# A change to a kernel

A Trainium2 kernel in raw Bass. Each change is traced through the code before it is run; then its result is given, and at the end why.

## The inputs

From the reference program:

~~~python
kernel_name = 'mk_sandwich_d1_jaxref_r4_7f2b18'
~~~

The reference program's inputs, by name, type and shape:

~~~text
L0_attn_x: float32 [16, 1024, 256]
L0_attn_w_qkv: float32 [256, 768]
L0_attn_w_proj: float32 [256, 256]
L0_ffn_W_base: float32 [256, 256]
L0_ffn_b_base: float32 [256]
L0_ffn_Wd1: float32 [8, 256, 64]
L0_ffn_bd1: float32 [8, 64]
L0_ffn_Wd2: float32 [8, 64, 256]
L0_ffn_bd2: float32 [8, 256]
L0_ffn_Wa_down: float32 [8, 256, 64]
L0_ffn_ba_down: float32 [8, 64]
L0_ffn_Wa_up: float32 [8, 64, 256]
L0_ffn_ba_up: float32 [8, 256]
~~~

## The kernel

This version passes the check below. Parts that the changes do not touch are left out, as marked.

~~~python
from contextlib import ExitStack
import concourse.bass as bass
from concourse import mybir
F32 = mybir.dt.float32
F16 = mybir.dt.float16
U32 = mybir.dt.uint32
ALU = mybir.AluOpType
ACT = mybir.ActivationFunctionType
AX = mybir.AxisListType
class Signal:
    def __init__(self, sem, per_batch, unit=1):
        self.sem, self.per_batch, self.unit = sem, per_batch, unit
    def at(self, batch, events):
        return (batch * self.per_batch + events) * self.unit
def first(batch):
    return isinstance(batch, int) and batch == 0
def sandwich_kernel(nc, x, w_qkv, w_proj, W_base, b_base, Wd1, bd1, Wd2, bd2, Wa_down, ba_down, Wa_up, ba_up, out):
    B, N, C = x.shape
    P = 128
    T = N // P
    KC = C // P
    HEADS, M = 16, 64
# ... lines 23 to 25 left out
    NE, _, HID = Wd1.shape
    EP = NE // 2
    EH = NE * HID
    HALF = N // 2
# ... lines 30 to 41 left out
    with ctx:
        def sb(name, shape, dt=F32):
            return ctx.enter_context(nc.sbuf_tensor(name, shape, dt))
# ... lines 45 to 47 left out
        ident = sb("ident", [P, P], F16)
# ... lines 49 to 64 left out
        wqkv = sb("wqkv", [P, 2, KC, 3 * C], F16)
# ... lines 66 to 116 left out
        X = sb("X", [P, PAIRS, XA])
        T1 = sb("T1", [P, PAIRS, XA])
        K2Tc = T1[:, :, :].rearrange("p a n -> p (a n)")[:, 0:PAIRS * M].rearrange("p (a m) -> p a m", a=PAIRS)
        G7 = sb("G7", [P, PAIRS, M])
        Bc = sb("Bc", [P, PAIRS, M])
        Wt = sb("Wt", [P, 2, P])
        u325 = sb("u325", [P, PAIRS, D])
        Z = sb("Z", [P, 3, PAIRS, D])
        Yblk = sb("Yblk", [P, PAIRS, HD2])
        dmaxb = Wt[0:PAIRS, 0, :].rearrange("p (j m) -> p j m", j=2)
        x16 = sb("x16", [P, T, 2, C], F16)
        x2T = sb("x2T", [P, T, 2, KC, P], F16)
        H = sb("H", [P, 2, T, EH], F16)
        xsum = sb("xsum", [P, KC])
        acc = sb("acc", [P, EP])
        accx = sb("accx", [P, EP, 2])
        x2c = sb("x2c", [P, 2, T])
        x2col = sb("x2col", [P, 2])
        negl = sb("negl", [1, NE])
        top8 = sb("top8", [1, 8])
        idx8 = sb("idx8", [1, 8], U32)
        dsel = sb("dsel", [P, 2, KC, HID], F16)
        usel = sb("usel", [HID + 1, C])
        bsel = sb("bsel", [HID, 1])
        hid = sb("hid", [HID + 1, N])
        ringA = [ctx.enter_context(nc.psum_tensor(f"ringA{i}", [P, 512], F32)) for i in range(3)]
        ringF = [ctx.enter_context(nc.psum_tensor(f"ringF{i}", [P, 512], F32)) for i in range(2)]
        NS = [ctx.enter_context(nc.psum_tensor(f"NS{i}", [P, 512], F32)) for i in range(2)]
# ... lines 145 to 153 stand in the diff
        USES_A += [("s1", k) for k in range(8)] + [("ss", 1)] + [("s1", k) for k in range(8, 16)]
        USES_A += [("pr", 0), ("pr", 1), ("pl", 0), ("pr", 2), ("pr", 3)]
        AHEAD = ("pl",)
        USES_F = ([("xs", 0)] + [("h", k) for k in range(T)] + [("gr", k) for k in range(EP)] + [("ls", 0)]
                  + [("dn", k) for k in range(2)] + [("ff", k) for k in range(4)])
        USES_F += [("pad", 0)] * (len(USES_F) % 2)
        USES_A += [("pad", 0)] * (-len(USES_A) % 3)
        kinds = {}
        for kind, k in USES_A + USES_F + [("sv", 3), ("ss", 3)]:
            kinds[kind] = max(kinds.get(kind, 0), k + 1)
        full = {kind: sig("full_" + kind, n) for kind, n in kinds.items()}
        freed = {kind: sig("freed_" + kind, n) for kind, n in kinds.items()}
        def bank(kind, k):
            if (kind, k) in USES_A:
                return ringA[USES_A.index((kind, k)) % 3]
            if kind == "sv":
                return (NS[0], NS[1], NS[0], KV)[k]
            if kind == "ss" and k != 1:
                return (KV, None, KV, NS[1])[k]
            return ringF[USES_F.index((kind, k)) % 2]
        def last_reader(b, kind, k):
            uses, n = (USES_A, 3) if (kind, k) in USES_A else (USES_F, 2)
            at = uses.index((kind, k))
            if kind in AHEAD:
                b = b - 1
            if at < n:
                b, at = b - 1, max(u for u in range(len(uses)) if u % n == at) + n
            last = isinstance(b, int) and b == B - 1
# ... lines 182 to 204 left out
        xt_in = sig("x_transposed", 2, 16)
# ... lines 206 to 240 left out
        x2hi = sig("x2hi", 2)
# ... lines 242 to 297 left out
        def _(sp):
# ... lines 299 to 313 left out
            def first_transposes():
                for g in range(2):
                    sp.wait_ge(xlo.sem, xlo.at(0, g + 1))
                    sp.dma_start_transpose(xT[:, 4 * g:4 * g + 4, :, :, :].rearrange("p t a k n -> p (t a k) n"),
                                           xin16[:, 4 * g:4 * g + 4, :].rearrange("p t c -> p (t c)")).then_inc(xt_in.sem, 16)
# ... lines 319 to 324 left out
            def residual(b):
                if not first(b):
# ... lines 327 to 335 left out
            def transposes(b):
                if not first(b):
                    sp.wait_ge(full["pk"].sem, full["pk"].at(b - 1, 8))
                    sp.sem_inc(s_apart, 1)
                    sp.wait_ge(full["pv"].sem, full["pv"].at(b - 1, 4))
                    sp.sem_inc(s_apart, 1)
                for g in range(2):
                    sp.wait_ge(xlo.sem, xlo.at(b, g + 1))
                    sp.sem_inc(s_apart, 1)
                    sp.dma_start_transpose(xT[:, 4 * g:4 * g + 4, :, :, :].rearrange("p t a k n -> p (t a k) n"),
                                           xin16[:, 4 * g:4 * g + 4, :].rearrange("p t c -> p (t c)")).then_inc(xt_in.sem, 16)
# ... lines 347 to 355 left out
            def fold_rows3(b):
                sp.wait_ge(freed["f3"].sem, freed["f3"].at(b, 1))
# ... lines 358 to 360 left out
            def body(b, more):
                if more:
                    sp.wait_ge(full["pl"].sem, full["pl"].at(b, 1))
                    sp.sem_inc(s_apart, 1)
                    sp.wait_ge(xt_in.sem, xt_in.at(b, 2))
                    sp.sem_inc(s_apart, 1)
                    sp.dma_start(xin[:, :, :], tok(x[b + 1, :, :])).then_inc(x_in.sem, 16)
                for j in range(4):
                    if j == 2:
                        if not first(b):
# ... lines 371 to 374 left out
                    sp.wait_ge(freed["pk"].sem, freed["pk"].at(b, 2 * j + 2))
                    sp.sem_inc(s_apart, 1)
                    S = KS if j < 2 else QS
                    for q in range(4):
                        if j == 2 and q == 2 and not first(b):
# ... lines 380 to 388 left out
                if not first(b):
# ... lines 390 to 393 left out
            for b in range(2, B - 1):
                body(b, True)
            body(B - 1, False)
            transposes2(B - 1)
            store(B - 1)
            sp.wait_ge(y_out.sem, y_out.at(B - 1, 1))
        @block.gpsimd
        def _(pool):
# ... lines 402 to 479 left out
            def norm1(b):
                inverse_std(b, 0, eps_ln)
                for g in range(2):
# ... lines 483 to 487 left out
                    else:
                        if not first(b):
# ... lines 490 to 503 left out
            def values16(b):
                for k in range(4):
                    rows = slice(2 * k, 2 * k + 2)
                    pool.wait_ge(freed["pv"].sem, freed["pv"].at(b, k + 1))
                    pool.sem_inc(s_apart, 1)
                    if k == 0 and not first(b):
# ... lines 510 to 524 left out
            def norm2(b):
                inverse_std(b, 2, eps_ln)
                if not first(b):
# ... lines 528 to 531 left out
                for g in range(2):
                    pool.wait_ge(x2hi.sem, x2hi.at(b, g + 1))
# ... lines 534 to 545 left out
            def body(b, more):
                if not first(b):
# ... lines 548 to 552 left out
                if first(b):
# ... lines 554 to 561 left out
            for b in range(2, B - 1):
                body(b, True)
            body(B - 1, False)
            norm2(B - 1)
            ffn_residual(B - 1)
        @block.scalar
        def _(act):
# ... lines 569 to 581 left out
            def staged(b, js):
                for j in js:
                    if j >= 2:
                        act.wait_ge(stk[j - 2].sem, stk[j - 2].at(b, 12))
                    for h in range(2):
                        k = 2 * j + h
                        A(stage[:, j % 2, 0, h * HALF:(h + 1) * HALF], take(b, "pk", k)[:, :], ACT.Copy)\
                            .then_inc(pk_hi.sem, 1)
# ... lines 590 to 606 left out
            def values(b, ks):
                for k in ks:
                    A(V[:, 2 * k:2 * k + 2, :, :], take(b, "pv", k)[:, :].rearrange("p (t a d) -> p t a d", t=2, a=PAIRS),
                      ACT.Copy).then_inc(freed["pv"].sem, 1)
# ... lines 611 to 613 left out
            def kernel2_transposed(b):
                act.wait_ge(k2t_full.sem, k2t_full.at(b, 2))
                for q in range(2):
                    A(K2Tc[:, 4 * q:4 * q + 4, :], NS[0][:, 4 * M * q:4 * M * (q + 1)].rearrange("p (a m) -> p a m", a=4), ACT.Copy)\
                        .then_inc(k2t_blk.sem, 1)
            def fold_rows3(b):
                A(F3T[:, :], take(b, "f3", 0)[0:2 * PAIRS, :].bitcast(F16)[:, 0:P], ACT.Copy).then_inc(freed["f3"].sem, 1)
            def fold_rows1(b):
                A(F1T, take(b, "f1", 0)[0:4 * PAIRS, :].bitcast(F16), ACT.Copy).then_inc(freed["f1"].sem, 1)
            def exp3(b, k):
# ... lines 624 to 630 left out
                elif k == 0 and not first(b):
# ... lines 632 to 641 left out
            def ns_copy(b, k):
                for q in range(2):
                    act.wait_ge(ns_b.sem, ns_b.at(b, 2 * k + q + 1))
                    A(T1[:, 4 * q:4 * q + 4, :], NS[q][:, 0:4 * XA].rearrange("p (a n) -> p a n", a=4), ACT.Copy)\
# ... lines 646 to 650 left out
            def halves2(b, groups):
                if not first(b):
                    act.wait_ge(full["gr"].sem, full["gr"].at(b - 1, EP))
                for g in groups:
                    act.wait_ge(xn2.sem, xn2.at(b, 4 * g + 4))
                    A(x16[:, 4 * g:4 * g + 4, 0, :], yout[:, 4 * g:4 * g + 4, :], ACT.Copy).then_inc(x2hi.sem, 1)
# ... lines 657 to 664 left out
                    A(hid[0:HID, k * HALF:(k + 1) * HALF], take(b, "dn", k)[0:HID, :], ACT.Relu,
                      scale=scale_w[0:HID, 3:4], bias=bsel[:, 0:1]).then_inc(freed["dn"].sem, 1)
            def ffn_out(b, k):
                A(yout[:, 2 * k:2 * k + 2, :], take(b, "ff", k)[:, :].rearrange("p (t c) -> p t c", t=2), ACT.Copy)\
                    .then_inc(freed["ff"].sem, 1)
            def ffn_reduction():
                act.wait_ge(s_set.sem, DVE_FFN_SCALES)
                act.wait_ge(s_setp.sem, POOL_CONSTS)
                for e in range(2):
                    rows = slice(e * HID, (e + 1) * HID)
                    for q in range(EP):
                        ins = A(rcol[rows, q:q + 1], ringF[1][rows, q * NE + 2 * q + e:q * NE + 2 * q + e + 1], ACT.Copy)
                ins.then_inc(s_red.sem, 1)
                for e in range(2):
                    rows = slice(e * HID, (e + 1) * HID)
                    blocks = ringF[0][rows, :].rearrange("p (q n) -> p q n", q=EP)[:, :, e * HID:(e + 1) * HID]
                    A(R2[rows, :, e * HID:(e + 1) * HID], blocks, ACT.Identity, scale=hid_sc[rows, 0:1])
                    A(R2[rows, :, P + C + e * HID:P + C + (e + 1) * HID], blocks, ACT.Identity, scale=hid_sc[rows, 3:4])
                act.wait_ge(s_red.sem, 1)
                A(rcol[:, :], rcol[:, :], ACT.Identity, scale=hid_sc[:, 2:3]).then_inc(s_red.sem, 1)
                act.wait_ge(s_red.sem, 2)
                for q in range(EP):
                    ins = A(R2[:, q, P:P + C], f_w2[:, q, :], ACT.Identity, scale=hid_sc[:, 1:2], bias=rcol[:, q:q + 1])
                ins.then_inc(s_red.sem, 1)
            def body(b, more):
                ffn = not first(b)
                staged(b, (0, 1))
                landmarks(b)
# ... lines 693 to 704 stand in the diff
                fold_rows3(b)
                kernel2_exp(b)
                if ffn:
                    for t in (1, 2, 3):
                        hidden(b - 1, t)
                for k in range(16):
                    exp3(b, k)
                    if k == 6:
                        kernel2_transposed(b)
                    if ffn and k in (1, 3, 5, 7):
                        hidden(b - 1, 4 + k // 2)
                fold_rows1(b)
                for k in range(5):
                    ns_copy(b, k)
                    if ffn and k == 4:
                        adapter(b - 1)
                    if first(b) and k == 0:
                        act.wait_ge(s_setpe.sem, 1)
                        for c in range(KC):
                            A(f_w2T[:, c, :, :], ringF[c][:, :].rearrange("p (q n) -> p q n", q=EP), ACT.Copy).then_inc(s_w2t.sem, 1)
                    if 1 <= k < 4:
                        exp1(b, 2 * k - 2)
                        exp1(b, 2 * k - 1)
                    if k == 3:
                        exp1(b, 6)
                        exp1(b, 7)
                    if more and 1 <= k < 3:
                        halves1(b + 1, (k - 1,))
# ... lines 733 to 735 left out
                if first(b):
# ... lines 737 to 747 left out
            for b in range(2, B - 1):
                body(b, True)
            body(B - 1, False)
            halves2(B - 1, (0, 1))
            sums2(B - 1)
            for t in range(T):
                hidden(B - 1, t)
            adapter(B - 1)
            for k in range(4):
                ffn_out(B - 1, k)
        @block.tensor
        def _(pe):
            MM = nc.tensor.matmul
            TR = nc.tensor.transpose
            made = [0]
            def ffn_weights(part):
# ... lines 764 to 770 left out
                elif part == 1:
                    pe.wait_ge(s_w2t.sem, 2)
                    for k in range(KC):
                        MM(ringF[0][:, :], onesm, f_d1[:, k, :], start=k == 0, stop=False)
                    MM(ringF[0][:, :], neg1, f_b1, start=False, stop=True)
# ... lines 776 to 778 left out
                    for k in range(KC):
                        MM(ringF[1][:, C:2 * C], onesm, f_base[:, k, :], start=k == 0, stop=k == KC - 1)
                    for e in range(NE):
                        for k in range(KC):
                            ins = MM(ringF[1][0:HID, 32 + e:33 + e], f_dn[:, k, e * HID:(e + 1) * HID], onesf[:, 0:1],
                                     start=k == 0, stop=k == KC - 1)
                    ins.then_inc(s_setpe.sem, 1)
                elif part == 2:
                    pe.wait_ge(s_set.sem, DVE_FFN_SUMS)
                    for q in range(EP):
                        for k in range(KC):
                            MM(ringF[0][:, q * P:(q + 1) * P], f_w2T[:, k, q, :], f_w2T[:, k, q, :], start=k == 0, stop=k == KC - 1)
                    for q in range(EP):
                        for k in range(KC):
                            MM(ringF[1][:, q * NE:(q + 1) * NE], f_w2T[:, k, q, :], b2T[:, k, :], start=k == 0, stop=k == KC - 1)
                    pe.wait_ge(s_set.sem, DVE_FFN_MAX)
                    TR(ringF[1][0:4, P:2 * P], amax[:, 0:4], identf[:, :])
                    for k in range(KC):
                        ins = MM(ringF[1][0:1, 64:64 + NE], onesf[:, 0:1], b2s[:, k, :], start=k == 0, stop=k == KC - 1)
                    ins.then_inc(s_setpe.sem, 1)
                elif part == 3:
                    pe.wait_ge(s_set.sem, DVE_FFN_ROWS)
                    MM(ringF[1][:, 80:84], mxb, identf[0:4, 0:4], start=True, stop=True).then_inc(s_setpe.sem, 1)
            pe.wait_ge(s_set.sem, DVE_QKV_MAX)
            TR(ringF[0][0:4, 0:P], amax[:, 0:4], identf[:, :]).then_inc(s_qkvpe.sem, 1)
            pe.wait_ge(s_set.sem, DVE_QKV_ROWS)
            MM(ringF[1][:, 80:84], mxb, identf[0:4, 0:4], start=True, stop=True).then_inc(s_qkvpe.sem, 1)
            PASSES = ((0, 0), (1, 0), (0, 1))
            def three(dst, left, right):
                n = 0
                for k in range(KC):
                    for a, c in PASSES:
                        ins = MM(dst, left(a, k), right(c, k), start=n == 0, stop=n == 3 * KC - 1)
                        n += 1
                return ins
            def done(ins, kind):
                ins.then_inc(full[kind].sem, 1)
            def get(b, kind, k):
                reader, batch, events = last_reader(b, kind, k)
# ... lines 818 to 823 stand in the diff
                ps = get(b, "pl", 0)
                for k in range(KC):
                    for t in range(T):
                        for h in range(2):
                            ins = MM(ps[:, k * M + 8 * t:k * M + 8 * t + 8],
                                     xin16[:, t, h * C + k * P:h * C + (k + 1) * P], pool16[:, :],
                                     start=h == 0, stop=h == 1)
                done(ins, "pl")
            def landmark_stacks(b):
                pe.wait_ge(freed["kl"].sem, freed["kl"].at(b, 1))
                for k in range(2):
                    ps = get(b, "lk", k)
                    for i in range(2):
                        q = 2 * k + i
                        for a, part in enumerate((0, 0, 1)):
                            ins = MM(ps[32 * a:32 * a + 32, i * 2 * P:(i + 1) * 2 * P], ident[:, 32 * q:32 * q + 32],
                                     LB[:, 0, part, :, :].rearrange("p g n -> p (g n)"), start=True, stop=True)
                    done(ins, "lk")
                ps = get(b, "lk", 2)
                for q in range(4):
                    for a, part in enumerate((0, 1, 0)):
                        ins = MM(ps[32 * a:32 * a + 32, q * P:(q + 1) * P], ident[:, 32 * q:32 * q + 32],
                                 LC[:, part, :, :].rearrange("p g m -> p (g m)"), start=True, stop=True)
                done(ins, "lk")
                pe.wait_ge(freed["ql"].sem, freed["ql"].at(b, 1))
                for k in range(2):
                    ps = get(b, "lq", k)
                    for i in range(2):
                        q = 2 * k + i
                        for a, part in enumerate((0, 0, 1)):
                            ins = MM(ps[32 * a:32 * a + 32, i * 2 * P:(i + 1) * 2 * P], ident[:, 32 * q:32 * q + 32],
                                     LB[:, 1, part, :, :].rearrange("p g n -> p (g n)"), start=True, stop=True)
                    done(ins, "lq")
            def tokens(b, ks):
                for k in ks:
                    j, h = k // 2, k % 2
                    c0 = (C if j < 2 else 0) + (j % 2) * P
                    ps = get(b, "pk", k)
                    if k == 0 and first(b):
                        pe.wait_ge(freed["pl"].sem, freed["pl"].at(0, 1))
                    done(three(ps[:, :], lambda a, kc: wqkv[:, a, kc, c0:c0 + P],
                               lambda a, kc: xT[:, 4 * h:4 * h + 4, a, kc, :]), "pk")
            def values(b, ks):
                for k in ks:
                    ps = get(b, "pv", k)
                    for i in range(2):
                        t = 2 * k + i
                        ins = three(ps[:, i * C:(i + 1) * C], lambda a, kc: xT[:, t, a, kc, :],
# ... lines 872 to 877 stand in the diff
                for kind, c0 in (("kl", C), ("ql", 0)):
                    ps = get(b, kind, 0)
                    for g in range(2):
                        ins = three(ps[:, g * M:(g + 1) * M], lambda a, kc: wqkv[:, a, kc, c0 + g * P:c0 + (g + 1) * P],
                                    lambda a, kc: xlT[:, a, kc, :])
                    done(ins, kind)
                values(b, (0, 1))
                landmark_stacks(b)
            def kernel2_scores(b):
                pe.wait_ge(freed["lk"].sem, freed["lk"].at(b, 3))
                pe.wait_ge(freed["lq"].sem, freed["lq"].at(b, 2))
                if not first(b):
                    pe.wait_ge(th_done.sem, th_done.at(b - 1, 3))
                for p in range(PAIRS):
                    ins = MM(NS[0][:, p * M:(p + 1) * M], QlB[0:96, p, :], KlC[0:96, p, :], start=True, stop=True)
                ins.then_inc(s2_full.sem, 1)
            def halves(dst, left, right, p):
                for e in range(2):
                    r = slice(e * M, (e + 1) * M)
                    ins = MM(dst[r, :], left[r, p, :], right(r, e, p), start=True, stop=True)
                return ins
            def kernel2_transpose(b):
                pe.wait_ge(k2.sem, k2.at(b, 5))
                if not first(b):
                    pe.wait_ge(th_done.sem, th_done.at(b - 1, 4))
                for q in range(2):
                    for i in range(4):
                        ins = halves(NS[0][:, (4 * q + i) * M:(4 * q + i + 1) * M], K2c,
# ... lines 906 to 910 left out
            def first_iterate(b):
                pe.wait_ge(dm.sem, dm.at(b, 3))
                MM(KV[:, DM + P:DM + P + PAIRS], Wt[0:PAIRS, 0, :], identf[0:PAIRS, 0:PAIRS],
                   start=True, stop=True).then_inc(cb_full.sem, 1)
                pe.wait_ge(k2t_blk.sem, k2t_blk.at(b, 2))
                for p in range(PAIRS):
                    ins = halves(NS[0][:, p * M:(p + 1) * M], K2Tc, lambda r, e, p: K2Tc[r, p, :], p)
                ins.then_inc(a0_full.sem, 1)
            def maxima3(b, k):
                p, h = k // 2, k % 2
                if k == 0:
                    pe.wait_ge(stk[0].sem, stk[0].at(b, 12))
                if p == 4:
                    pe.wait_ge(stk[1].sem, stk[1].at(b, 12))
                ps = get(b, "m3", k)
                done(MM(ps[:, :], QlB[0:96, p, :], KS[0:96, p, h * HALF:(h + 1) * HALF], start=True, stop=True), "m3")
            def maxima1(b, k):
# ... lines 928 to 931 left out
                for i in range(4):
                    p = 4 * h + i
                    ins = MM(ps[:, i * P:(i + 1) * P], QS[0:96, p, t * P:(t + 1) * P], KlB[0:96, p, :], start=True, stop=True)
                done(ins, "m1")
            def fold3_transpose(b):
                pe.wait_ge(m3_step.sem, m3_step.at(b, 4))
                done(TR(get(b, "f3", 0)[0:2 * PAIRS, :].bitcast(F16)[:, 0:P], F3[:, :, :].rearrange("p a j -> p (a j)"),
                        ident[:, :]), "f3")
            def fold1_transpose(b):
                pe.wait_ge(m1_step.sem, m1_step.at(b, 3))
                ps = get(b, "f1", 0)[0:4 * PAIRS, :].bitcast(F16)
                for t in range(T):
                    ins = TR(ps[:, t * P:(t + 1) * P], F1[:, t, :, :].rearrange("p a j -> p (a j)"), ident[:, :])
                done(ins, "f1")
            def scores3(b, k):
# ... lines 947 to 951 left out
                for j in range(GP):
                    p = g * GP + j
                    ins = MM(ps[:, j * P:(j + 1) * P], KS[0:rows, p, t * P:(t + 1) * P], QlB[0:rows, p, :], start=True, stop=True)
                done(ins, "s3")
            def sum_values(b, k):
                g, t = k // T, k % T
                pe.wait_ge(e_lo.sem, e_lo.at(b, k + 1))
                if k == 0:
                    pe.wait_ge(v16.sem, v16.at(b, 6))
                    if not first(b):
                        pe.wait_ge(w_done.sem, w_done.at(b - 1, 4))
                acc_bank = (KV, NS[1])[g]
                for j in range(GP):
                    p = g * GP + j
                    cols = slice(j * P, (j + 1) * P)
                    MM(acc_bank[:, j * VW:(j + 1) * VW], E16[:, k % 4, 0, cols], V16[:, t, p, 0:VW], start=t == 0 and j == 0,
                       stop=False, skip_group_check=True)
                    ins = MM(acc_bank[:, j * VW + HD2:(j + 1) * VW], E16[:, k % 4, 1, cols], V16[:, t, p, HD2:VW], start=False,
                             stop=t == T - 1, skip_group_check=True)
                ins.then_inc(kv_full.sem, 1)
            def scores1(b, k):
# ... lines 973 to 976 left out
                done(MM(ps[:, :], KlB[:, p, :], QS[:, p, h * HALF:(h + 1) * HALF], start=True, stop=True), "s1")
            def ns_first(b, k):
# ... lines 979 to 982 left out
                for q in range(2):
                    if k:
                        pe.wait_ge(ns_x.sem, ns_x.at(b, 2 * k - 1 + q))
                    for p in range(4 * q, 4 * q + 4):
                        ins = halves(NS[q][:, (p % 4) * XA:(p % 4 + 1) * XA], X[:, :, 0:M], lambda r, e, p: X[r, p, :], p)
                    ins.then_inc(ns_full.sem, 1)
            def ns_second(b, k):
                for q in range(2):
                    pe.wait_ge(ns_t.sem, ns_t.at(b, 2 * k + q + 1))
                    for p in range(4 * q, 4 * q + 4):
                        ins = halves(NS[q][:, (p % 4) * XA:(p % 4 + 1) * XA], Bc, lambda r, e, p: T1[r, p, :], p)
                    ins.then_inc(ns_full.sem, 1)
            def thin(b, i, with_ffn):
# ... lines 996 to 1000 left out
                for p in range(PAIRS):
                    ins = halves(NS[i % 2][:, p * D:(p + 1) * D], left,
# ... lines 1003 to 1006 left out
            def tiled(dst, left, i):
                for j in range(GP):
                    ins = MM(dst[32 * j:32 * j + 32, :], left(j), E[:, (GP * i + j) % ESLOTS, :], start=True, stop=True)
                return ins
            def sum_exponentials(b, i):
                pe.wait_ge(freed["s1"].sem, freed["s1"].at(b, GP * (i + 1)))
                if i == 2:
                    pe.wait_ge(freed["ss"].sem, freed["ss"].at(b, 1))
                if i == 3:
                    pe.wait_ge(freed["sv"].sem, freed["sv"].at(b, 2))
                done(tiled(bank("ss", i), lambda j: sel32[:, :], i), "ss")
            def attend(b, i):
# ... lines 1019 to 1022 left out
                if i == 3:
                    pe.wait_ge(freed["ss"].sem, freed["ss"].at(b, 3))
                done(tiled(bank("sv", i), lambda j: Yblk[:, (i % 2) * GP + j, :], i), "sv")
            def output_projection(b, ks):
                for k in ks:
# ... lines 1028 to 1030 left out
                    for i in range(2):
                        t = 2 * k + i
                        for kc in range(KC):
                            ins = MM(ps[:, i * C:(i + 1) * C], svT[:, kc, t * P:(t + 1) * P], wproj[:, kc, :],
                                     start=kc == 0, stop=kc == KC - 1)
                    done(ins, "pr")
            def channel_sums(b):
                pe.wait_ge(x2hi.sem, x2hi.at(b, 2))
                pe.wait_ge(x2lo.sem, x2lo.at(b, 2))
                ps = get(b, "xs", 0)
                for k in range(KC):
                    n = 0
                    for t in range(T):
                        for part in range(2):
                            ins = MM(ps[:, k:k + 1], x16[:, t, part, k * P:(k + 1) * P], ones16[:, 0:1],
# ... lines 1046 to 1048 left out
            def hidden(b, t):
                if first(b) and t == 0:
# ... lines 1051 to 1055 left out
                for kc in range(KC):
                    for a, c in PASSES:
                        ins = MM(ps[:, :], x2T[:, t, a, kc, :], wd1[:, c, kc, :], start=n == 0, stop=n == 5)
                        n += 1
                done(ins, "h")
            def gram(b, q, tiles):
# ... lines 1062 to 1065 left out
                for t in tiles:
                    first, last = t == 0, t == T - 1
                    for i, (a, dst, src) in enumerate((
# ... lines 1069 to 1071 left out
                        ins = MM(dst, H[:, a, t, own], src, start=first and i == 0, stop=last and i >= 3, skip_group_check=True)
                if T - 1 in tiles:
                    done(ins, "gr")
            def losses(b):
# ... lines 1076 to 1078 left out
                MM(ps[0:1, 0:NE], onesf[:, 0:1], accx[:, :, :].rearrange("p q e -> p (q e)"), start=True, stop=False)
                for k in range(KC):
                    ins = MM(ps[0:1, 0:NE], xsum[:, k:k + 1], m2b2T[:, k, :], start=False, stop=k == KC - 1)
                done(ins, "ls")
            def adapter(b):
                pe.wait_ge(sel.sem, sel.at(b, 3))
                for k in range(2):
                    ps = get(b, "dn", k)
                    done(three(ps[0:HID, :], lambda a, kc: dsel[:, a, kc, :],
                               lambda a, kc: x2T[:, 4 * k:4 * k + 4, a, kc, :]), "dn")
            def ffn_bank(b, k):
                if k:
                    get(b, "ff", k)
                else:
                    pe.wait_ge(freed["dn"].sem, freed["dn"].at(b, 2))
            def ffn_part(b, k, i, part):
                t = 2 * k + i
                reg = bank("ff", k)[:, i * C:(i + 1) * C]
                for n in range(2 * part, 2 * part + 2):
                    kc, (a, c) = n // 3, PASSES[n % 3]
                    if n < 3 * KC:
                        MM(reg, x2T[:, t, a, kc, :], wbase[:, c, kc, :], start=n == 0, stop=False)
                    elif n == 3 * KC:
                        ins = MM(reg, hid[:, t * P:(t + 1) * P], usel[:, :], start=False, stop=True)
                        if i == 1:
                            done(ins, "ff")
            def ffn(b, k):
                ffn_bank(b, k)
                for i in range(2):
                    for part in range(4):
                        ffn_part(b, k, i, part)
            def body(b, more):
                ffn_too = not first(b)
# ... lines 1112 to 1138 stand in the diff
                        hidden(b - 1, 4 + k // 2)
                    if k == 10:
                        denominator_rows(b)
                    if k == 12:
                        first_iterate(b)
                sum_values(b, 13)
                if ffn_too:
                    gram(b - 1, 0, range(0, T // 2))
                for k in range(14, 16):
                    sum_values(b, k)
                fold1_transpose(b)
                if ffn_too:
                    gram(b - 1, 0, range(T // 2, T))
                for k in range(5):
                    ns_first(b, k)
                    if first(b):
                        ffn_weights(k)
                    if ffn_too and k < 3:
                        gram(b - 1, k + 1, range(0, T // 2))
                    elif ffn_too and k == 3:
                        losses(b - 1)
                    elif ffn_too:
                        adapter(b - 1)
                    if 1 <= k < 4:
                        scores1(b, 2 * k - 2)
                        scores1(b, 2 * k - 1)
                    ns_second(b, k)
                    if k == 3:
# ... lines 1167 to 1171 left out
                    if ffn_too and k == 4:
                        ffn(b - 1, 0)
                for i in range(4):
                    thin(b, i, ffn_too and i > 0)
                    if i == 0:
                        sum_exponentials(b, 1)
                attend(b, 0)
                for k in range(8, 11):
                    scores1(b, k)
                attend(b, 1)
                for k in range(11, 14):
                    scores1(b, k)
                sum_exponentials(b, 2)
                for k in range(14, 16):
                    scores1(b, k)
                attend(b, 2)
                sum_exponentials(b, 3)
                output_projection(b, (0, 1))
                attend(b, 3)
                if more:
                    pool_tokens(b + 1)
                output_projection(b, (2, 3))
            pe.wait_ge(s_set.sem, 1)
            pool_tokens(0)
            pe.wait_ge(s_set.sem, DVE_QKV)
            pe.wait_ge(s_const.sem, 32)
            body(0, True)
            body(1, True)
# ... lines 1200 to 1206 stand in the diff
                gram(B - 1, q, range(T))
            losses(B - 1)
            adapter(B - 1)
            for k in range(4):
                ffn(B - 1, k)
        @block.vector
        def _(dve):
            V_ = nc.vector
            made = [0]
            def step(ins):
                made[0] += 1
                ins.then_inc(s_set.sem, 1)
                dve.wait_ge(s_set.sem, made[0])
            def both(ins_list):
                step(ins_list[-1])
            def token_statistics(b, i, src, ready, per, tiles):
                for t in tiles:
                    if t % per == 0:
                        dve.wait_ge(ready.sem, ready.at(b, t // per + 1))
                    V_.bn_stats(stats[:, i, t, :], src[:, t, :]).then_inc(st_done[i].sem, 1)
            def aggregate(b, i):
                dve.wait_ge(st_done[i].sem, st_done[i].at(b, T))
                dve.sem_inc(s_apart, 1)
                for t in range(T):
                    V_.bn_aggr(mv[:, i, t, :], stats[:, i, t, :]).then_inc(st_done[i].sem, 1)
            amx = lambda dst, src, ax: V_.tensor_reduce(dst, src, ax, ALU.max, apply_absolute_value=True)
            def split(src, col, hi, lo):
                step(V_.tensor_scalar(src, src, inv_w[:, col:col + 1], None, ALU.mult))
# ... lines 1235 to 1239 left out
            def scales(cols):
                step(V_.tensor_scalar(scale_w[:, cols], ringF[1][:, 80 + cols.start:80 + cols.stop], TINY, None, ALU.max))
                step(V_.tensor_scalar(scale_w[:, cols].bitcast(U32), scale_w[:, cols].bitcast(U32), 0x7F800000, None, ALU.bitwise_and))
                step(V_.reciprocal(inv_w[:, cols], scale_w[:, cols]))
            dve.wait_ge(s_setp.sem, POOL_EARLY)
            V_.reduce_sum(head_mask[:, :], hm4.rearrange("p q j -> p j q"), AX.X)
            step(V_.tensor_copy(ident[:, :], identf[:, :]))
# ... lines 1247 to 1259 left out
            split(f_qkv, 0, wqkv[:, 0, :, :], wqkv[:, 1, :, :])
# ... lines 1261 to 1311 left out
            def staged(b, ks):
                for k in ks:
                    j, h = k // 2, k % 2
                    dve.wait_ge(pk_hi.sem, pk_hi.at(b, k + 1))
                    cols = slice(h * HALF, (h + 1) * HALF)
                    V_.tensor_tensor(stage[:, j % 2, 1, cols], bank("pk", k)[:, :], stage[:, j % 2, 0, cols],
                                     ALU.subtract).then_inc(freed["pk"].sem, 1)
            def landmarks(b):
                for n, kind in enumerate(("kl", "ql")):
# ... lines 1321 to 1324 left out
                    for h in range(2):
                        cols = slice(h * M, (h + 1) * M)
                        ins = V_.scalar_tensor_tensor(out=LB[:, n, 1, :, cols], in0=ps, scalar=head_mask[:, h:h + 1],
                                                      in1=LB[:, n, 0, :, cols], op0=ALU.mult, op1=ALU.subtract)
                    ins.then_inc(freed[kind].sem, 1)
            bcast = lambda v, n: v.unsqueeze(2).to_broadcast([v.shape[0], PAIRS, n])
            def kernel2_softmax(b):
                dve.wait_ge(s2_full.sem, s2_full.at(b, 1))
                s2 = NS[0][:, :].rearrange("p (a m) -> p a m", a=PAIRS)
# ... lines 1334 to 1352 left out
            def first_iterate(b):
# ... lines 1354 to 1357 left out
                V_.tensor_tensor(X[:, :, 0:M], NS[0][:, :].rearrange("p (a m) -> p a m", a=PAIRS), bcast(cinv[:, :], M),
                                 ALU.mult).then_inc(a0_done.sem, 1)
            def maxima3(b, k):
                V_.reduce_max(mx3[:, k // 2, k % 2:k % 2 + 1], take(b, "m3", k)[:, :], AX.X).then_inc(freed["m3"].sem, 1)
            def fold3_rows(b):
                dve.wait_ge(freed["m3"].sem, freed["m3"].at(b, 16))
# ... lines 1364 to 1384 left out
            def values_take(b, g):
                dve.wait_ge(kv_full.sem, kv_full.at(b, T * (g + 1)))
                V_.tensor_copy(kvs[:, 4 * g:4 * g + 4, :], (KV, NS[1])[g][:, 0:GP * VW].rearrange("p (a n) -> p a n", a=GP))                    .then_inc(w_done.sem, 1)
# ... lines 1388 to 1408 left out
            def ns_b_blocks(b, k):
                dve.wait_ge(ns_g.sem, ns_g.at(b, k + 1))
                for q in range(2):
                    dve.wait_ge(ns_full.sem, ns_full.at(b, 4 * k + q + 1))
                    ps = NS[q][:, 0:4 * XA].rearrange("p (a n) -> p a n", a=4)
                    V_.scalar_tensor_tensor(out=Bc[:, 4 * q:4 * q + 4, :], in0=ps[:, :, 0:M], scalar=-0.25,
                                            in1=G7[:, 4 * q:4 * q + 4, :], op0=ALU.mult, op1=ALU.add).then_inc(ns_b.sem, 1)
            def ns_update(b, k):
                for q in range(2):
                    dve.wait_ge(ns_full.sem, ns_full.at(b, 4 * k + q + 3))
                    ps = NS[q][:, 0:4 * XA].rearrange("p (a n) -> p a n", a=4)
                    V_.scalar_tensor_tensor(out=X[:, 4 * q:4 * q + 4, :], in0=X[:, 4 * q:4 * q + 4, :], scalar=3.25,
                                            in1=ps, op0=ALU.mult, op1=ALU.add).then_inc(ns_x.sem, 1)
            def thin(b, i):
                dve.wait_ge(th_full.sem, th_full.at(b, i + 1))
                ps = NS[i % 2][:, 0:PAIRS * D].rearrange("p (a d) -> p a d", a=PAIRS)
# ... lines 1425 to 1435 left out
            def invert_sums(b, i, part):
                cols = slice((i // 2) * HALF + part * HALF // 2, (i // 2) * HALF + (part + 1) * HALF // 2)
                if part == 0:
                    dve.wait_ge(full["ss"].sem, full["ss"].at(b, i + 1))
                ins = V_.reciprocal(svT[:, i % 2, cols], bank("ss", i)[:, part * HALF // 2:(part + 1) * HALF // 2])
                if part:
                    ins.then_inc(freed["ss"].sem, 1)
            def attended(b, i):
                half = svT[:, i % 2, (i // 2) * HALF:(i // 2 + 1) * HALF]
                dve.wait_ge(freed["ss"].sem, freed["ss"].at(b, i + 1))
# ... lines 1446 to 1459 left out
            def gram(b, q):
                if q == 0:
                    if not first(b):
# ... lines 1463 to 1465 left out
                if first(b) and q == 0:
# ... lines 1467 to 1470 left out
                dve.wait_ge(freed["gr"].sem, freed["gr"].at(b, EP))
                dve.wait_ge(x2s.sem, x2s.at(b, 4))
                for e in range(2):
                    ins = V_.tensor_scalar(accx[:, :, e], acc[:, :], half_mask[:, e:e + 1], x2col[:, 1:2], ALU.mult, ALU.add)
                ins.then_inc(ax.sem, 1)
            def route(b):
                V_.scalar_tensor_tensor(out=negl[:, :], in0=take(b, "ls", 0)[0:1, 0:NE], scalar=-1.0, in1=b2sq[:, :],
                                        op0=ALU.mult, op1=ALU.subtract).then_inc(freed["ls"].sem, 1)
                dve.wait_ge(freed["ls"].sem, freed["ls"].at(b, 1))
                dve.sem_inc(s_apart, 1)
                V_.max(top8[:, :], negl[:, :]).then_inc(rt.sem, 1)
                dve.wait_ge(rt.sem, rt.at(b, 1))
                dve.sem_inc(s_apart, 1)
                V_.max_index(idx8[:, :], top8[:, :], negl[:, :]).then_inc(rt.sem, 1)
                dve.wait_ge(rt.sem, rt.at(b, 2))
                dve.sem_inc(s_apart, 1)
                if first(b):
                    dve.wait_ge(s_setp.sem, POOL_DONE)
                expert = V_.value_load(idx8[0:1, 0:1], min_val=0, max_val=NE - 1)
                V_.tensor_copy(dsel[:, :, :, :].rearrange("p a k h -> p (a k h)"),
                               wdown[:, bass.ds(expert, 1), :, :, :].rearrange("p e a k h -> p (e a k h)")).then_inc(sel.sem, 1)
                V_.tensor_copy(usel[:, :], wup[:, bass.ds(expert, 1), :].rearrange("p e c -> p (e c)")).then_inc(sel.sem, 1)
                V_.tensor_copy(bsel[:, :], bdownT[:, bass.ds(expert, 1)]).then_inc(sel.sem, 1)
            def body(b, more):
                ffn = not first(b)
                staged(b, range(4))
                landmarks(b)
                if ffn:
# ... lines 1499 to 1510 stand in the diff
                    for t in range(3):
                        hidden(b - 1, t)
                for k in range(16):
                    maxima1(b, k)
                    if ffn and k == 0:
                        hidden(b - 1, 3)
                    if ffn and k in (2, 4, 6, 8):
                        hidden(b - 1, 3 + k // 2)
                    if k == 2:
                        kernel2_normalise(b)
                    if more and k in (1, 3, 5, 7):
                        token_statistics(b + 1, 0, xin, x_in, T, range(k - 1, k + 1))
                    if more and k == 8:
                        aggregate(b + 1, 0)
                    if k == 8:
                        denominator_sums(b)
                    if ffn and k == 9:
                        sum_of_squares(b - 1)
                    if k == 11:
                        denominator_maxima(b)
                    if k == 13:
                        first_iterate(b)
                    if k == 14:
                        ns_linear(b, 0)
                fold1_rows(b)
                values_take(b, 1)
                values_place(b)
                for k in range(5):
# ... lines 1539 to 1542 left out
                    if k < 4:
# ... lines 1544 to 1550 left out
                        if first(b) and k == 1:
                            ffn_sums()
                        if first(b) and k == 2:
                            ffn_rows()
                        if first(b) and k == 3:
# ... lines 1556 to 1582 left out
            for b in range(2, B - 1):
                body(b, True)
            body(B - 1, False)
            attn_residual(B - 1)
            statistics(B - 1, 2, xres, x1_done, 4)
            for t in range(T):
                hidden(B - 1, t)
            sum_of_squares(B - 1)
            for q in range(EP):
                gram(B - 1, q)
            losses(B - 1)
            route(B - 1)
            statistics(B - 1, 3, yout, freed["ff"], 2)
# ... lines 1596 to 1616 left out
~~~

## The check

Each version is built for the chip and then run in the instruction-level simulator with its race detector on. The run must end, and the outputs must be finite and agree with the reference within bounds. A version can fail by a data race, a semaphore race, a deadlock, NaN or inf, wrong values, a read of memory that it has not written, or a refusal by the build. The simulator fills memory that was never written with NaN and refuses most reads of bytes that still belong to an earlier tile.

## Change 1, to the kernel above

~~~diff
--- before.py
+++ after.py
@@ -145,9 +145,8 @@
         KV = ctx.enter_context(nc.psum_tensor("KV", [P, 512], F32))
         USES_A = ([("pk", k) for k in range(4)] + [("kl", 0), ("ql", 0)] + [("pv", k) for k in range(2)]
                   + [("lk", k) for k in range(3)] + [("lq", k) for k in range(2)] + [("pk", k) for k in (4, 5)]
-                  + [("m3", k) for k in range(4)] + [("pk", 6), ("m3", 4), ("pk", 7)]
-                  + [("m3", k) for k in range(5, 9)] + [("pv", 2)] + [("m3", k) for k in range(9, 13)] + [("pv", 3)]
-                  + [("m3", k) for k in range(13, 16)] + [("f3", 0)])
+                  + [("m3", k) for k in range(4)] + [("pv", 2)] + [("m3", k) for k in range(4, 8)] + [("pv", 3), ("pk", 6)]
+                  + [("m3", 8), ("m3", 9), ("pk", 7)] + [("m3", k) for k in range(10, 16)] + [("f3", 0)])
         for k in range(16):
             USES_A += [("m1", k), ("s3", k)]
         USES_A += [("f1", 0)]
@@ -693,12 +692,12 @@
                 values(b, (0, 1))
                 landmark_stack(b)
                 staged(b, (2,))
+                values(b, (2, 3))
                 if ffn:
                     halves2(b - 1, (0,))
                 staged(b, (3,))
                 if ffn:
                     halves2(b - 1, (1,))
-                values(b, (2, 3))
                 if ffn:
                     sums2(b - 1)
                     hidden(b - 1, 0)
@@ -818,6 +817,12 @@
                 if not (isinstance(batch, int) and batch < 0):
                     pe.wait_ge(reader.sem, reader.at(batch, events))
                 return bank(kind, k)
+            def keep_warm(cols, times=1):
+                for _ in range(times):
+                    MM(NS[1][:, 0:cols], ident[:, :], wqkv[:, 0, 0, 0:cols], start=True, stop=True)
+            def stir(times):
+                for _ in range(times):
+                    MM(NS[1][:, 264:392], ident[:, :], wqkv[:, 0, 0, 0:P], start=False, stop=False, skip_group_check=True)
             def pool_tokens(b):
                 pe.wait_ge(xhi.sem, xhi.at(b, 2))
                 pe.wait_ge(xlo.sem, xlo.at(b, 2))
@@ -872,6 +877,9 @@
                                     lambda a, kc: wqkv[:, a, kc, 2 * C:3 * C])
                     done(ins, "pv")
             def project(b):
+                if first(b):
+                    pe.wait_ge(xt_in.sem, xt_in.at(0, 1))
+                    keep_warm(512, 8)
                 pe.wait_ge(xt_in.sem, xt_in.at(b, 2))
                 tokens(b, range(4))
                 pe.wait_ge(freed["pl"].sem, freed["pl"].at(b, 1))
@@ -1112,27 +1120,37 @@
                 project(b)
                 tokens(b, (4, 5))
                 kernel2_scores(b)
-                for k in range(4):
+                if not first(b):
+                    pe.wait_ge(freed["ss"].sem, freed["ss"].at(b - 1, 4))
+                for k in range(16):
+                    if k not in (0, 4, 8, 10):
+                        keep_warm(512)
                     maxima3(b, k)
-                tokens(b, (6,))
-                for k in range(4, 16):
-                    maxima3(b, k)
-                    if k == 4:
-                        tokens(b, (7,))
-                    if k in (8, 12):
-                        values(b, (k // 4,))
+                    if k in (3, 7):
+                        values(b, (k // 4 + 2,))
+                    if k in (7, 9):
+                        keep_warm(512, 2)
+                        tokens(b, (k // 2 + 3,))
                 if ffn_too:
                     channel_sums(b - 1)
                     hidden(b - 1, 0)
+                if first(b):
+                    keep_warm(512, 6)
                 fold3_transpose(b)
+                if first(b):
+                    keep_warm(512, 6)
                 if ffn_too:
                     for t in (1, 2, 3):
                         hidden(b - 1, t)
                 for k in range(16):
                     maxima1(b, k)
                     scores3(b, k)
+                    if k in (1, 2, 4):
+                        keep_warm(512)
                     if k >= 3:
                         sum_values(b, k - 3)
+                    if 11 <= k < 15:
+                        stir(2)
                     if k == 6:
                         kernel2_transpose(b)
                     if ffn_too and k in (1, 3, 5, 7):
@@ -1200,7 +1218,11 @@
             for b in range(2, B - 1):
                 body(b, True)
             body(B - 1, False)
+            pe.wait_ge(freed["ss"].sem, freed["ss"].at(B - 1, 4))
+            pe.wait_ge(x2hi.sem, x2hi.at(B - 1, 1))
+            keep_warm(512, 12)
             channel_sums(B - 1)
+            keep_warm(512, 12)
             for t in range(T):
                 hidden(B - 1, t)
             for q in range(EP):
@@ -1499,12 +1521,10 @@
                     attn_residual(b - 1)
                     statistics(b - 1, 2, xres, x1_done, 4)
                 staged(b, (4, 5))
-                for k in range(4):
+                for k in range(16):
+                    if k in (8, 10):
+                        staged(b, (k // 2 + 2,))
                     maxima3(b, k)
-                for k in range(4, 16):
-                    maxima3(b, k)
-                    if k == 4:
-                        staged(b, (6, 7))
                 fold3_rows(b)
                 kernel2_softmax(b)
                 if ffn:
~~~

### Trace

1. Hunks in order.
   - USES_A: reorders the "pk", "pv" and "m3" uses over ringA's three banks.
   - ACT body: `values(b, (2, 3))` moves up to just after `staged(b, (2,))`.
   - PE: new `keep_warm` and `stir`, both writing NS[1] and reading ident and wqkv.
   - PE `project`: a new wait on xt_in at (0, 1), then 8 `keep_warm`, first batch only.
   - PE body: new wait on freed["ss"], a merged 16-trip maxima3 loop, warm matmuls, and stirs at k 11 to 14.
   - PE tail: two new waits and 24 warm matmuls.
   - DVE body: staged 6 and 7 move to k = 8 and 10.

2. Does the ring list agree with PE issue order? The new list gives pk0-3 at 0-3, kl 4, ql 5, pv0-1 at 6-7, lk 8-10, lq 11-12, pk4-5 at 13-14, m3 0-3 at 15-18, pv2 19, m3 4-7 at 20-23, pv3 24, pk6 25, m3 8-9 at 26-27, pk7 28, m3 10-15 at 29-34, f3 35. The total is 36; the old list is 15+4+3+4+1+4+1+3+1 = 36, so later positions keep their banks. PE: k = 3 gives `values` 3//4+2 = 2; k = 7 gives `values` 3 and then `tokens` 7//2+3 = 6; k = 9 gives `tokens` 7. The two orders are identical.

3. Do the consumers follow the same order? DVE runs maxima 0-7, staged 8//2+2 = 6, maxima 8 and 9, staged 10//2+2 = 7, maxima 10-15. ACT runs pk4, pk5, pv2, pv3, pk6, pk7. Both are subsequences of the list.

4. Can these queues wait in a circle? m3 9 (use 27) waits for use 24, pv3, which ACT frees straight after staged(2). pk7 (28) waits for pk6 (25), which DVE frees at k = 8 after ACT's pk_hi for 6. ACT reaches that after `halves2(b - 1, (0,))`, whose xn2 comes from norm2(b-1), fed by the DVE statistics issued before `staged(b, (4, 5))`. `act.wait_ge(stk[j - 2].sem, ...)` for j = 3 needs stk[1], which SP feeds from tokens 2 and 3. m3 8 also needs only stk[1]. No printed edge returns to a later PE instruction. Part of the SP and Pool bodies is left out, but the printed lines give no cycle.

5. Are the warm operands legal and written? ident is [P, P] F16, and wqkv[:, 0, 0, 0:512] is in range if 3C = 768: `c0` takes two blocks of P, so C = 256. The output is 512 fp32, exactly one bank. `pe.wait_ge(s_set.sem, DVE_QKV)` comes before body(0), and the ident step precedes the wqkv split on the DVE's counted chain. Operands close.

6. Who else holds NS[1] while it is warmed? In batch 0 nothing printed uses it before ns or sum_values. For later batches its last use is ss 3, since `return (KV, None, KV, NS[1])[k]`. DVE reads it in invert_sums, and `freed["ss"]` rises at part 1. The added `freed["ss"].at(b - 1, 4)` covers that read. The preceding use, sv 1, is read before `freed["sv"].at(b, 2)`, which PE awaits before ss 3. thin's odd banks are older still. The 16-trip loop, the fold3 bursts and the tail bursts are therefore ordered; the tail has its own wait at (B-1, 4).

7. Do warm matmuls or stirs damage sum_values? g = 1 starts with sum_values(8), called at k = 11. The last warm matmul in that loop is at k = 4. At k = 11, sum_values(8) issues its start with j = 0; by the Trainium skill's PSUM page that clears the written bits of the whole bank. stir then writes columns 264:392 with start=False: the first overwrites, and the remaining seven of 2 x 4 = 8 add, all finite. The accumulators take GP * VW columns. VW's definition is left out; a width of 66 would end at 264, exactly where stir begins. No printed line contradicts disjointness.

8. Does a stir meet values_take on the same bank? The DVE waits for kv_full at T * 2 = 16. The last stir is at k = 14, before sum_values 12 to 15, and TensorE matmuls complete in program order, so all stirs are done. ns_first later writes each XA-wide region with start=True. Closed.

9. The new wait in `project`: `pe.wait_ge(xt_in.sem, xt_in.at(0, 1))`. xt_in is `sig("x_transposed", 2, 16)`, so the value is (0*2+1)*16 = 16. Producers in `first_transposes`: for g = 0 and g = 1, SP waits xlo at g+1 and issues `dma_start_transpose(...).then_inc(xt_in.sem, 16)`. Which increments can meet 16? Only `xlo.at(0, 2)` stands between the two issues, and nothing makes SP wait for the first DMA's completion. Both can be in flight on one semaphore, together worth 32.

10. Does the queue order the two? The Trainium skill's DMA page says that completion is not FIFO per issuing engine, and that with two DMAs in flight on one semaphore a wait for the first's total can be passed with part of the count from the second. So 16 can be met by g = 0, by g = 1, or by a mixture. Previously every printed wait on xt_in used at(b, 2), all 32, which only the pair can reach. The four stk stages likewise have a semaphore each, awaited at 12.

11. Is that harmless because the warm matmuls read no xT? Data is safe: `pe.wait_ge(xt_in.sem, xt_in.at(b, 2))` follows before tokens. The semaphore fault remains: more than one set of increments can meet the wait for 16, which makes it a semaphore race. It lies in batch 0 and every run passes through it.

12. Remaining waits. The tail's `x2hi.at(B - 1, 1)` counts increments of ACT alone, in queue order, so it is sound. The freed["ss"] waits count DVE alone. Neither blocks PE on later PE work: for `freed["ss"]`, attended(3) already precedes the last output projection, and `x2hi` needs only PE work issued before the tail.

13. Weighing: ring order, NS[1] ownership and progress hold on the printed lines. The partial wait at 16 over two unordered transposes is the one defect, met near the start of batch 0. The remaining doubt is whether the detector treats two transposes on SP's queue as ordered. The forecast is a semaphore race, with values otherwise correct.

Verdict before the run: it fails with a semaphore race (chance of passing: 36 in 100).

### Result

The version failed with a semaphore race.

~~~text
SemaphoreRace: PE (I-8373) waits for semaphore $171 x_transposed >= 16, which can be met by SP (I-72) (incremented it to 16) and also by SP (I-74) (incremented it to 32): on hardware the wait may pass after either.
~~~

## Trying a fix

Steps 9 and 10 found it: PE (I-8373) awaits x_transposed, $171, at 16, while SP's unordered transposes I-72 and I-74 bring 16 and 32. Only 32 is sound; the warm matmuls read no xT, so the partial wait can go, and SP stays unserialized.

~~~diff
--- before.py
+++ after.py
@@ -879,5 +879,4 @@
             def project(b):
                 if first(b):
-                    pe.wait_ge(xt_in.sem, xt_in.at(0, 1))
                     keep_warm(512, 8)
                 pe.wait_ge(xt_in.sem, xt_in.at(b, 2))
~~~

Every printed wait on xt_in again asks for both transposes. The eight warm matmuls need only ident and wqkv, which DVE_QKV covers before body(0), and NS[1] has no printed earlier user. They can start earlier than before, a risk only if left-out setup touches NS[1]. A second fault could hide in the unstopped stirs or in the stir columns, since VW is not printed; the other new waits count one engine each. Chance of passing: 82 in 100.

The patched version passed the check.

The run confirms that dropping the wait for 16 clears the race and exposes no second fault; the patched version was not run on a chip. It cures the fault and keeps all eight warm matmuls, but gives up tying their start to a first transpose. A wait in `first_transposes` before the second issue would keep that tie, at the cost of the transposes' overlap. That `DVE_QKV` covers both operands rests on left-out lines.

## Why change 1 failed

The deciding rule is that a wait for part of a semaphore's count, where DMAs raise it and the waiter knows none of them complete yet, needs the increments it does not count to be ordered after the wait, or after the increments it does count. Here neither order exists. The Trainium skill's DMA page gives the hardware ground, and a mixture of both DMAs' partial counts can meet the wait too. Before the change, batch 0 was protected because `project` asked for the full count.

On a chip no data would be harmed by this wait: `keep_warm` reads `ident` and `wqkv`, not `xT`, and `tokens` still follows the wait for 32. Only the warm-up's start would shift. That is read from the code, not run.

The trace in hindsight. The cause was reached in steps 9 and 10, and the message settles step 13's doubt about two transposes on SP's queue. Two details are loosely put. Step 10 says that every printed wait on xt_in "used at(b, 2), all 32"; 32 is the share of one batch, and the value waited for is (2b + 2) * 16, so 32 at batch 0 and 64 at batch 1. Step 4 says "m3 8 also needs only stk[1]", which holds among the stk semaphores; use 26 also shares its bank with use 23, so `get` also waits on m3 7's reader. The DVE frees that earlier, so the conclusion stands. Steps 4, 7, 10 and 12 rest partly on left-out lines: SP and Pool bodies, VW, the definition of `stk`, and the waits of `output_projection`. The first result does not show those, though the patched version keeps that code and passed.

To carry over. When a change adds a wait for part of a semaphore's count, check that each increment it does not count is ordered after the wait or after the increments it counts; two DMAs in flight together give neither order, so a wait for one DMA's share identifies neither of them.
